# Selective scan block, two attention stages and batch normalisation over 32 images

A Trainium2 kernel in raw Bass, and a series of changes to it. Each change is traced through the code, then its result is given.

Each engine runs its own instruction stream, and the streams are ordered only by named semaphores, most of whose targets `wait` computes as `b * PER[name] + k`. For each of 32 images the scan takes 32 steps (16 states by two chunks of 512 columns): ScalarE makes the decays, VectorE runs `tensor_tensor_scan`, GpSimd combines products, and TensorE sums in `psY`. The attention of the previous image is interleaved with these steps as 16 tiles of 128 queries, two tiles to a group. A tile goes from scores in `psE` to exponentials in a two-slot `p` with sums in `rsum`, then through scaling by `rinv` and transposes in `psT` to `pt`, and `values` accumulates each group in `psA`. `attended` moves the group to `x2` or `fa`, and a last pass applies batch normalisation and adds the saved tensors.

## The inputs

The reference program's inputs, by name, type and shape:

~~~text
x: float32 [32, 128, 32, 32]
L0_conv_weight: float32 [4, 4, 32]
L0_conv_bias: float32 [4, 32]
L1_conv_ln_w: float32 [128]
L1_conv_ln_b: float32 [128]
L1_conv_W_in: float32 [512, 128]
L1_conv_conv_w: float32 [256, 4]
L1_conv_conv_b: float32 [256]
L1_conv_W_x: float32 [40, 256]
L1_conv_W_dt: float32 [256, 8]
L1_conv_b_dt: float32 [256]
L1_conv_A_log: float32 [256, 16]
L1_conv_Dp: float32 [256]
L1_conv_W_out: float32 [128, 256]
L2_conv_Wq: float32 [128, 128]
L2_conv_bq: float32 [128]
L2_conv_Wk: float32 [128, 128]
L2_conv_bk: float32 [128]
L2_conv_Wv: float32 [128, 128]
L2_conv_bv: float32 [128]
L2_conv_gamma: float32 [1]
L3_conv_theta_w: float32 [64, 128]
L3_conv_phi_w: float32 [64, 128]
L3_conv_conv_w: float32 [128, 128]
L3_conv_gamma: float32 [128]
L3_conv_beta: float32 [128]
~~~

## The kernel

This version passes the check below. Parts that the changes do not touch are left out, as marked.

~~~python
from contextlib import ExitStack
import concourse.bass as bass
from concourse import mybir
NB, C, HH, WW = 32, 128, 32, 32
L = HH * WW
F = C // 4
DI = 2 * C
NH = DI // C
NS = 16
KC = 4
DR = C // 16
CH = 512
NCH = L // CH
BCR = 2 * NS
NROW = 3 * BCR
TB = L // 128
HD = C // 2
STEPS = NCH * NS
TILES = TB
GT = 2
NG = 2 * TILES // GT
GL = GT * 128
EPS0, EPS_LN, EPS_BN = 1e-5, 1e-5, 1e-5
def build(nc, x, w0, b0, ln_w, ln_b, w_in, conv_w, conv_b, w_x, w_dt, b_dt, a_log, dp, w_out,
          w_q, b_q, w_k, b_k, w_v, b_v, gam, th_w, ph_w, cv_w, bn_g, bn_b, out):
    fp32, bf16 = mybir.dt.float32, mybir.dt.bfloat16
    ALU = mybir.AluOpType
    ACT = mybir.ActivationFunctionType
    AX = mybir.AxisListType.X
    ctx = ExitStack()
    with ctx:
        def sb(name, shape, dt=fp32):
            return ctx.enter_context(nc.sbuf_tensor(name, shape, dt))
        def pb(name, shape):
            return ctx.enter_context(nc.psum_tensor(name, shape, fp32))
        def sem(name):
            return ctx.enter_context(nc.semaphore(name))
        x2_dram = nc.dram_tensor("x2_scratch", [NB, C, L], fp32).ap()
        f_dram = nc.dram_tensor("f_scratch", [NB, C, L], fp32).ap()
        ident = sb("ident", [128, 128])
        mask32 = sb("mask32", [128, 32])
        sel = sb("sel", [128, BCR, 128], bf16)
# ... lines 43 to 90 left out
        da = sb("da", [128, 2, NH, CH])
        dbu = sb("dbu", [128, 2, NH, CH])
        hs = sb("hs", [128, 2, NH, CH])
        hlast = sb("hlast", [128, NS, NH])
        cs = sb("cs", [128, 2, CH])
        pa = sb("pa", [128, 2, NH, CH])
        pc = sb("pc", [128, NH, CH])
        x1 = sb("x1", [128, L])
        x1g = sb("x1g", [128, L])
        qa = sb("qa", [128, L])
        ka = sb("ka", [128, L])
        va = sb("va", [128, TB, C])
        p = sb("p", [128, 2, L])
        pt = sb("pt", [128, 2, TB, GL])
        fa = sb("fa", [128, L])
        x2 = sb("x2", [128, L])
        nm = sb("nm", [128, 2])
        rsum = sb("rsum", [128, 2])
        rinv = sb("rinv", [128, 2])
        bst = sb("bst", [128, NB, NG // 2, 6])
        mv = sb("mv", [128, 2])
        g = du
        fbuf = [t[:, :, :] for t in (delta, xc)] + [t[:, :, :, :].rearrange("p a h n -> p a (h n)") for t in (hs, da)]
        xbuf = [t[:, :, :] for t in (du, sz)] + [t[:, :, :, :].rearrange("p a h n -> p a (h n)") for t in (pa, dbu)]
        SLOTS = len(fbuf)
        ROUNDS = NB // (2 * SLOTS)
        psE = pb("psE", [128, 2, CH])
        psY = pb("psY", [128, NH, CH])
        psR = pb("psR", [128, CH])
        psT = pb("psT", [128, 2, CH])
        psA = pb("psA", [128, CH])
        def flat(t):
            return t[:, :, :].rearrange("p a n -> p (a n)")
        def split(t):
            return flat(t).rearrange("p (j n) -> p j n", j=TB)
        S = {}
        def s(name):
            if name not in S:
                S[name] = sem(name)
            return S[name]
        for name in ("weights_in", "consts_made", "setup_chain", "mean0", "stats_chain", "stats_act",
                     "st_centred", "st_turned", "st_copied", "st_gram",
                     "x_in", "xr_in0", "xr_in1", "x2_out", "f_out", "fin_chain", "fin_act", "pe_setup",
                     "fscaled", "fsum"):
            s(name)
        for k in range(4):
            s(f"xl{k}")
        for k in range(SLOTS):
            s(f"fl{k}")
            s(f"out{k}")
        PER = dict(
            cent_mm=NCH, xcen_ok=NCH, sq_ok=NCH, var_mm=NCH, lnv_ok=NCH, rs_ok=NCH, xn_ok=NCH,
            xi_mm=2 * NCH, xi_ok=2 * NCH, tap0=2 * NCH, conv=2 * (KC - 1) * NCH, z_mm=2 * NCH, z_ok=2 * NCH, xc_ok=2 * NCH,
            dbl_mm=NCH, dt_ok=NCH, hi_ok=NCH, r1_ok=NCH, midb_ok=NCH, mid_ok=NCH, r2_ok=NCH, low_ok=NCH,
            dpre_mm=2 * NCH, sp_abs=2 * NCH, sp_relu=2 * NCH, sp_exp=2 * NCH, sp_ln=2 * NCH,
            delta_ok=2 * NCH, du_ok=2 * NCH,
            b_mm=STEPS, c_mm=STEPS, dbu_ok=STEPS, c_ok=STEPS, da_ok=2 * STEPS, h_ok=2 * STEPS,
            hlast_ok=NS, prod=STEPS, pair=STEPS // 2, pair_mm=STEPS // 2, g_ok=NCH,
            x1_mm=NCH, x1_ok=NCH, x1g_ok=NCH,
            q_mm=1, k_mm=2, v_mm=2, q_ok=1, k_ok=2, v_ok=2,
            e_mm=16, nm_ok=16, p_ok=16, turn=32, pt_ok=32, rinv_ok=16, pn_ok=16, av_mm=NG,
            out_ok=NG, bn_ok=NG // 2,
        )
        for name in PER:
            s(name)
        def wait(eng, name, b, k):
            value = b * PER[name] + k
            if isinstance(value, int) and value <= 0:
                return
            eng.wait_ge(S[name], value)
        def at(eng, name, value):
            if isinstance(value, int) and value <= 0:
                return
            eng.wait_ge(S[name], value)
        PARAMS = [
            (w_in_t[:, :], w_in), (w_x_t[:, :, 0:BCR], w_x[:, :, DR:]), (w_x_t[:, :, BCR:2 * BCR], w_x[:, :, DR:]),
            (w_x_t[:, :, 2 * BCR:NROW], w_x[:, :, DR:]), (w_x_t[:, :, NROW:], w_x[:, :, 0:DR]),
            (w_dt_t[NROW:NROW + DR, :], w_dt), (w_out_t[:, :, :], w_out), (w_q_t[:, :], w_q), (w_k_t[:, :], w_k),
            (w_v_t[:, :], w_v), (th_r[:, :], th_w), (ph_r[:, :], ph_w), (cv_t[:, :], cv_w),
            (neg_a[:, :, :], a_log), (taps[:, :, :], conv_w), (w0s[:, :, :], w0),
            (c_b0, b0), (c_lnw, ln_w), (c_lnb, ln_b), (c_bq, b_q), (c_bk, b_k), (c_bv, b_v),
            (c_gam, gam.to_broadcast([128, 1])), (c_bng, bn_g), (c_bnb, bn_b), (c_cb, conv_b), (c_bdt, b_dt), (c_dp, dp),
        ]
        slots = [xin, xres, x1g, fa]
        centred = [x1, x2]
        turned = [qa[:, 0:CH], qa[:, CH:L]]
        TILE_AT = [6, 7, 11, 12, 13, 14, 15, 16]
        TILE_STEP = {16 * m + TILE_AT[t]: (m, t) for m in range(2) for t in range(TILES)}
        LATE = 4
        AT_C, AT_X, AT_Z, AT_P = 2, 5, 9, 11
        AT_R, AT_Q, AT_V = 3, 4, 6
        def cols(c):
            return slice(c * CH, (c + 1) * CH)
        mark = {}
        with nc.Block() as block:
            @block.gpsimd
            def _(pool):
                n = [0]
                def link(ins):
                    n[0] += 1
                    ins.then_inc(S["consts_made"], 1)
                    pool.wait_ge(S["consts_made"], n[0])
# ... lines 193 to 204 left out
                def front(fb, fc, r):
                    h = {AT_P + 3: 0, AT_P + 4: 1}.get(r)
                    if h is not None:
                        i = 2 * fc + h + 1
                        wait(pool, "sp_relu", fb, i)
                        wait(pool, "sp_ln", fb, i)
                        pool.tensor_tensor(delta[:, h, cols(fc)], delta[:, h, cols(fc)], sp_l[:, h, :], ALU.add
                                           ).then_inc(S["delta_ok"], 1)
                        wait(pool, "delta_ok", fb, i)
                        wait(pool, "xc_ok", fb, i)
                        wait(pool, "x1_mm", fb - 1, fc + 1)
                        pool.tensor_tensor(du[:, h, cols(fc)], delta[:, h, cols(fc)], xc[:, h, cols(fc)], ALU.mult
                                           ).then_inc(S["du_ok"], 1)
                def products(b, k):
# ... lines 219 to 230 left out
                    if k < NS:
                        pool.tensor_copy(hlast[:, k, :], hs[:, sl, :, CH - 1]).then_inc(S["hlast_ok"], 1)
                    if k % 2 == 1:
                        wait(pool, "prod", b, k + 1)
                        pool.tensor_tensor(pa[:, pair % 2, :, :], pa[:, pair % 2, :, :], pc[:, :, :], ALU.add
                                           ).then_inc(S["pair"], 1)
                def image(b, scan, more):
                    for c in range(NCH):
                        for r in range(NS):
                            if c == 0 and scan:
                                front(b, 1, r)
                            if c == 1 and more:
                                front(b + 1, 0, r)
                            if scan:
                                products(b, NS * c + r)
# ... lines 246 to 253 left out
            def _(dve):
                dve.wait_ge(S["weights_in"], 16 * len(PARAMS))
                dve.wait_ge(S["consts_made"], mark["consts"])
                dve.wait_ge(S["mean0"], 2)
                dve.tensor_scalar(c_nshift, c_mean, -1.0 / L, None, ALU.mult).then_inc(S["mean0"], 1)
                n = [0]
                def link(ins, name="stats_chain"):
# ... lines 261 to 292 left out
                def cov(i, j):
                    return q0[:, 5 * i + j:5 * i + j + 1]
                def mean(i):
                    return q0[:, 5 * i + 4:5 * i + 5]
                def low(i, j):
                    return q0[:, 20 + 4 * i + j:21 + 4 * i + j]
                def inv(i, j):
                    return q0[:, 36 + 4 * i + j:37 + 4 * i + j]
                def mix(k, i):
                    return q0[:, 52 + 4 * k + i:53 + 4 * k + i]
# ... lines 303 to 350 left out
                def front(fb, fc, r):
                    for h, t in {AT_X + 1: [(0, 1), (0, 2)], AT_X + 3: [(0, 3), (1, 1)],
                                 AT_X + 4: [(1, 2), (1, 3)]}.get(r, []):
                        wait(dve, "tap0", fb, NH * fc + h + 1)
                        wait(dve, "conv", fb, (KC - 1) * (NH * fc + h) + t - 1)
                        dve.scalar_tensor_tensor(out=xc[:, h, cols(fc)], in0=xi[:, h, fc * CH + t:fc * CH + t + CH],
                                                 scalar=taps[:, h, t:t + 1], in1=xc[:, h, cols(fc)],
                                                 op0=ALU.mult, op1=ALU.add).then_inc(S["conv"], 1)
                    if r == AT_Z + 2:
                        wait(dve, "r1_ok", fb, fc + 1)
                        dve.tensor_copy(mid[2 * BCR:NROW, :], rem[2 * BCR:NROW, 0, :]).then_inc(S["mid_ok"], 1)
                    if r == AT_Z + 3:
                        wait(dve, "mid_ok", fb, fc + 1)
                        dve.tensor_tensor(rem[2 * BCR:NROW, 1, :], rem[2 * BCR:NROW, 0, :], mid[2 * BCR:NROW, :],
                                          ALU.subtract).then_inc(S["r2_ok"], 1)
                    if r == AT_Z + 4:
                        wait(dve, "r2_ok", fb, fc + 1)
                        dve.tensor_copy(bc[2 * BCR:NROW, cols(fc)], rem[2 * BCR:NROW, 1, :]).then_inc(S["low_ok"], 1)
                def normed(fb, fc):
                    wait(dve, "rs_ok", fb, fc + 1)
                    wait(dve, "xcen_ok", fb, fc + 1)
                    dve.tensor_tensor(xn[:, :], xcen[:, :], rstd[:, :], ALU.mult).then_inc(S["xn_ok"], 1)
                def rows(fb, fc):
                    wait(dve, "dbl_mm", fb, fc + 1)
# ... lines 375 to 378 left out
                def inputs(b, k):
# ... lines 380 to 384 left out
                    dve.tensor_tensor(dbu[:, sl, :, :], psR[:, :].unsqueeze(1).to_broadcast([128, NH, CH]),
                                      du[:, :, cols(ch)], ALU.mult).then_inc(S["dbu_ok"], 1)
                def scans(b, k):
                    ch, n_ = divmod(k, NS)
                    sl = k % 2
                    wait(dve, "prod", b, k - 1)
                    wait(dve, "hlast_ok", b, min(k - 1, NS))
                    if ch:
                        wait(dve, "hlast_ok", b, n_ + 1)
                    wait(dve, "dbu_ok", b, k + 1)
                    for h in range(NH):
                        wait(dve, "da_ok", b, 2 * k + h + 1)
                        dve.tensor_tensor_scan(hs[:, sl, h, :], da[:, sl, h, :], dbu[:, sl, h, :],
                                               hlast[:, n_, h:h + 1] if ch else 0.0, ALU.mult, ALU.add
                                               ).then_inc(S["h_ok"], 1)
                def gate(b, ch):
                    wait(dve, "pair_mm", b, NS // 2 * (ch + 1))
                    dve.tensor_tensor(g[:, :, cols(ch)], psY[:, :, :], sz[:, :, cols(ch)], ALU.mult
                                      ).then_inc(S["g_ok"], 1)
                def normalise(a, o):
                    if o - 1 in TILE_STEP:
                        m, t = TILE_STEP[o - 1]
                        i = TILES * m + t
                        sl = i % 2
                        wait(dve, "p_ok", a, i + 1)
                        dve.reciprocal(rinv[:, sl:sl + 1], rsum[:, sl:sl + 1]).then_inc(S["rinv_ok"], 1)
                        wait(dve, "rinv_ok", a, i + 1)
                        dve.tensor_scalar(p[:, sl, :], p[:, sl, :], rinv[:, sl:sl + 1], None, ALU.mult
                                          ).then_inc(S["pn_ok"], 1)
                def query(a):
                    wait(dve, "q_mm", a, 1)
                    dve.tensor_scalar(qa[:, :], flat(psE), c_bq, None, ALU.add).then_inc(S["q_ok"], 1)
                def row_max(a, o):
                    if o in TILE_STEP:
                        m, t = TILE_STEP[o]
                        i = TILES * m + t
                        wait(dve, "e_mm", a, i + 1)
                        wait(dve, "p_ok", a, i - 1)
                        dve.tensor_reduce(nm[:, i % 2:i % 2 + 1], flat(psE), AX, ALU.max, negate=True
                                          ).then_inc(S["nm_ok"], 1)
                def attended(a, o):
                    if o - 3 in TILE_STEP and TILE_STEP[o - 3][1] % GT == GT - 1:
                        m, t = TILE_STEP[o - 3]
                        gq = t // GT
                        i = NG // 2 * m + gq
                        part = slice(gq * GL, (gq + 1) * GL)
                        wait(dve, "av_mm", a, i + 1)
                        if m == 0:
                            if gq == 0:
                                at(dve, "x2_out", a * 16)
                            wait(dve, "x1g_ok", a, NCH)
                            dve.scalar_tensor_tensor(out=x2[:, part], in0=psA[:, 0:GL], scalar=c_gam, in1=x1g[:, part],
                                                     op0=ALU.mult, op1=ALU.add).then_inc(S["out_ok"], 1)
                        else:
                            if gq == 0:
                                at(dve, "f_out", a * 16)
                            dve.tensor_copy(fa[:, part], psA[:, 0:GL]).then_inc(S["out_ok"], 1)
                            wait(dve, "out_ok", a, i + 1)
                            dve.bn_stats(bst[:, bass.ds(a, 1), gq, :].rearrange("p a s -> p (a s)"), fa[:, part]
                                         ).then_inc(S["bn_ok"], 1)
                def image(b, scan, more, att, late):
                    for c in range(NCH):
                        for r in range(NS):
                            k = NS * c + r
                            now = [(b - 1, k)] if att else []
                            if late and k < LATE:
                                now.append((b - 2, 2 * NS + k))
                            if scan:
                                inputs(b, k)
                            front_of = (b, 1) if c == 0 and scan else (b + 1, 0) if c == 1 and more else None
                            if front_of and r == AT_C + 3:
                                normed(*front_of)
                            if front_of and r == AT_Z + 2:
                                rows(*front_of)
                            for a, o in now:
                                normalise(a, o)
                            if att and k == 2:
                                gate(b - 1, 1)
                            if scan and k == NS + 2:
                                gate(b, 0)
                            if front_of and r == AT_Z:
                                front(*front_of, r)
                            if scan:
                                scans(b, k)
                            if att and k == AT_Q + 1:
                                query(b - 1)
                            if front_of and r != AT_Z:
                                front(*front_of, r)
                            for a, o in now:
                                row_max(a, o)
                                attended(a, o)
# ... lines 476 to 487 left out
                image(NB + 1, False, False, False, True)
                wait(dve, "bn_ok", NB, 0)
                n[0] = 0
                link(dve.bn_aggr(mv[:, :], bst[:, :, :, :].rearrange("p b q s -> p (b q s)")), "fin_chain")
# ... lines 492 to 497 left out
                def fin(i):
                    for k in range(SLOTS):
                        at(dve, "fscaled", i * SLOTS + k + 1)
                        dve.tensor_tensor(fbuf[k], fbuf[k], xbuf[k], ALU.add).then_inc(S["fsum"], 1)
                fin(0)
                with dve.Fori(1, ROUNDS) as i:
                    fin(i)
            @block.scalar
            def _(act):
                act.wait_ge(S["weights_in"], 16 * len(PARAMS))
                act.wait_ge(S["xl0"], 16)
                act.activation(x1[:, :], xin[:, :], ACT.Copy, accum_out=c_mean).then_inc(S["mean0"], 1)
                act.activation(neg_a[:, :, :], neg_a[:, :, :], ACT.Exp).then_inc(S["mean0"], 1)
                act.wait_ge(S["mean0"], 3)
# ... lines 512 to 526 left out
                def front(fb, fc, r):
                    if r == AT_C:
                        wait(act, "cent_mm", fb, fc + 1)
                        wait(act, "xn_ok", fb, fc)
                        act.activation(xcen[:, :], psT[:, 0, :], ACT.Identity, bias=c_cc).then_inc(S["xcen_ok"], 1)
                        act.activation(sq[:, :], psT[:, 0, :], ACT.Square, bias=c_cc).then_inc(S["sq_ok"], 1)
                    if r == AT_C + 2:
                        wait(act, "var_mm", fb, fc + 1)
                        act.activation(lnv[:, :], psE[:, 0, :], ACT.Ln, bias=c_v).then_inc(S["lnv_ok"], 1)
                        wait(act, "lnv_ok", fb, fc + 1)
                        act.activation(rstd[:, :], lnv[:, :], ACT.Exp, scale=-0.5).then_inc(S["rs_ok"], 1)
                    if r == AT_X:
                        for h in range(NH):
                            wait(act, "xi_mm", fb, 2 * fc + h + 1)
                            lo = KC - 1 + fc * CH
                            act.activation(xi[:, h, lo:lo + CH], psT[:, h, :], ACT.Identity, bias=c_wb[:, h:h + 1]
                                           ).then_inc(S["xi_ok"], 1)
                    if r in (AT_X, AT_X + 1):
                        h = r - AT_X
                        wait(act, "pair_mm", fb - 1, NS // 2 * (fc + 1))
                        wait(act, "xi_ok", fb, 2 * fc + h + 1)
                        act.activation(xc[:, h, cols(fc)], xi[:, h, fc * CH:fc * CH + CH], ACT.Identity,
                                       bias=c_cb[:, h:h + 1], scale=taps[:, h, 0:1]).then_inc(S["tap0"], 1)
                    if r == AT_Z:
                        for h in range(NH):
                            wait(act, "conv", fb, (KC - 1) * (NH * fc + h + 1))
                            act.activation(xc[:, h, cols(fc)], xc[:, h, cols(fc)], ACT.Silu).then_inc(S["xc_ok"], 1)
                        for h in range(NH):
                            wait(act, "z_mm", fb, 2 * fc + h + 1)
                            act.activation(sz[:, h, cols(fc)], psT[:, h, :], ACT.Silu, bias=c_wb[:, NH + h:NH + h + 1]
                                           ).then_inc(S["z_ok"], 1)
                    if r == AT_Z + 1:
                        wait(act, "dbl_mm", fb, fc + 1)
                        act.activation(bc[0:NROW, cols(fc)], psE[0:NROW, 0, :], ACT.Copy).then_inc(S["hi_ok"], 1)
                        act.preload_act_table_set("natural_log_exp_and_others")
                    if r in (AT_P, AT_P + 1):
                        h = r - AT_P
                        wait(act, "dpre_mm", fb, 2 * fc + h + 1)
                        act.activation(sp_e[:, h, :], psT[:, h, :], ACT.Abs, bias=c_bdt[:, h:h + 1]
                                       ).then_inc(S["sp_abs"], 1)
                        act.activation(delta[:, h, cols(fc)], psT[:, h, :], ACT.Relu, bias=c_bdt[:, h:h + 1]
                                       ).then_inc(S["sp_relu"], 1)
                    if r in (AT_P + 2, AT_P + 3):
                        h = r - AT_P - 2
                        wait(act, "sp_abs", fb, 2 * fc + h + 1)
                        act.activation(sp_e[:, h, :], sp_e[:, h, :], ACT.Exp, scale=-1.0).then_inc(S["sp_exp"], 1)
                        wait(act, "sp_exp", fb, 2 * fc + h + 1)
                        act.activation(sp_l[:, h, :], sp_e[:, h, :], ACT.Ln, bias=1.0).then_inc(S["sp_ln"], 1)
                def middle(fb, fc):
                    wait(act, "r1_ok", fb, fc + 1)
                    act.activation(bc[BCR:2 * BCR, cols(fc)], rem[BCR:2 * BCR, 0, :], ACT.Copy).then_inc(S["midb_ok"], 1)
                def decay(b, k):
                    ch, n = divmod(k, NS)
                    for h in range(NH):
                        if n == 0:
                            wait(act, "delta_ok", b, NH * ch + h + 1)
                        wait(act, "h_ok", b, 2 * (k - 2) + h + 1)
                        act.activation(da[:, k % 2, h, :], delta[:, h, cols(ch)], ACT.Exp,
                                       scale=neg_a[:, h, n:n + 1]).then_inc(S["da_ok"], 1)
                def c_row(b, k):
                    wait(act, "c_mm", b, k + 1)
                    wait(act, "prod", b, k - 1)
                    act.activation(cs[:, k % 2, :], psR[:, :], ACT.Copy).then_inc(S["c_ok"], 1)
                def turned_out(a, o):
                    if o - 1 in TILE_STEP:
                        m, t = TILE_STEP[o - 1]
                        i = TILES * m + t
                        for q in range(2):
                            wait(act, "turn", a, 2 * i + q + 1)
                            if t % GT == 0:
                                wait(act, "av_mm", a, i // GT - 1)
                            act.activation(pt[:, i // GT % 2, 4 * q:4 * q + 4, 128 * (t % GT):128 * (t % GT) + 128],
                                           psT[:, q, :].rearrange("p (j i) -> p j i", j=4), ACT.Copy
                                           ).then_inc(S["pt_ok"], 1)
                def key(a, m):
                    wait(act, "k_mm", a, m + 1)
                    if m == 0:
                        act.activation(ka[:, :], flat(psT), ACT.Identity, bias=c_bk).then_inc(S["k_ok"], 1)
                    else:
                        act.activation(ka[:, :], flat(psT), ACT.Copy).then_inc(S["k_ok"], 1)
                def value(a, m):
                    wait(act, "v_mm", a, m + 1)
                    act.activation(va[:, :, :], split(psT), ACT.Copy).then_inc(S["v_ok"], 1)
                def residual(b, ch):
                    wait(act, "x1_mm", b, ch + 1)
                    act.activation(x1[:, cols(ch)], psE[:, 1, :], ACT.Identity, bias=c_c0).then_inc(S["x1_ok"], 1)
                    wait(act, "out_ok", b - 1, NG // 4 * (ch + 1))
                    act.activation(x1g[:, cols(ch)], psE[:, 1, :], ACT.Identity, bias=c_c0g).then_inc(S["x1g_ok"], 1)
                def numer(a, o):
                    if o in TILE_STEP:
                        m, t = TILE_STEP[o]
                        i = TILES * m + t
                        wait(act, "nm_ok", a, i + 1)
                        wait(act, "turn", a, 2 * (i - 1))
                        act.activation(p[:, i % 2, :], flat(psE), ACT.Exp, bias=nm[:, i % 2:i % 2 + 1],
                                       accum_out=rsum[:, i % 2:i % 2 + 1]).then_inc(S["p_ok"], 1)
                BEFORE_DECAY = (AT_C + 2, AT_Z + 1, AT_P + 1)
                def image(b, scan, more, att, late):
                    for c in range(NCH):
                        for r in range(NS):
                            k = NS * c + r
                            now = [(b - 1, k)] if att else []
                            if late and k < LATE:
                                now.append((b - 2, 2 * NS + k))
                            front_of = (b, 1) if c == 0 and scan else (b + 1, 0) if c == 1 and more else None
                            if att and r == AT_Q + 1:
                                key(b - 1, c)
                            if scan:
                                c_row(b, k)
                            if att and r == AT_V + 1:
                                value(b - 1, c)
                            for a, o in now:
                                if r == 1:
                                    turned_out(a, o)
                            if front_of and r in BEFORE_DECAY:
                                front(*front_of, r)
                            if scan and (k < STEPS - 1 or more):
                                decay(*((b, k + 1) if k < STEPS - 1 else (b + 1, 0)))
                            if att and k == AT_R:
                                residual(b - 1, 1)
                            if scan and k == NS + AT_R:
                                residual(b, 0)
                            if front_of and r not in BEFORE_DECAY and r != AT_P:
                                front(*front_of, r)
                            if front_of and r == AT_Z + 2:
                                middle(*front_of)
                            for a, o in now:
                                if r != 1:
                                    turned_out(a, o)
                            for a, o in now:
                                numer(a, o)
                            if front_of and r == AT_P:
                                front(*front_of, r)
                for r in range(NS):
                    front(0, 0, r)
                    if r == AT_Z + 1:
                        middle(0, 0)
# ... lines 664 to 674 left out
                def images(dram, i, k):
                    return dram[bass.ds(2 * (i * SLOTS + k), 2), :, :].rearrange("a c l -> c a l")
# ... lines 677 to 683 left out
                def store(i, k):
                    at(act, "fsum", i * SLOTS + k + 1)
                    act.dma_start(images(out, i, k), fbuf[k]).then_inc(S[f"out{k}"], 16)
# ... lines 687 to 690 left out
            def _(pe):
                def mm(dst, lhsT, rhs, start=True, stop=True):
                    return pe.matmul(dst, lhsT, rhs, start=start, stop=stop)
                def wide(dst, lhsT, rhs, rows=128):
# ... lines 695 to 699 left out
                for e in range(4):
                    last = mm(psY[:, 0, e:e + 1], w_in_t[:, 128 * e:128 * e + 128], c_lnb)
                mm(psA[:, 0:C], ph_r[:, :], th_r[:, :]).then_inc(S["pe_setup"], 1)
                def st_turn(m, k, q):
                    at(pe, "st_centred", m + 1)
                    at(pe, "st_copied", 2 * (m - 1) + q + 1)
                    for j in range(4):
                        last = pe.transpose(psT[:, q, 128 * j:128 * j + 128],
                                            centred[k][:, (4 * q + j) * 128:(4 * q + j + 1) * 128], ident[:, :])
                    last.then_inc(S["st_turned"], 1)
                def st_gram(m, q, start=False, stop=False):
                    at(pe, "st_copied", 2 * m + q + 1)
                    for j in range(4):
                        blk = turned[q][:, 128 * j:128 * j + 128]
                        last = mm(psR[:, 0:128], blk, blk, start=start and j == 0, stop=stop and j == 3)
                    last.then_inc(S["st_gram"], 1)
                def stat(m, k, start=False):
                    for q in range(2):
# ... lines 718 to 728 left out
                for i in range(4):
                    last = mm(psT[0:32, 0, 5 * i:5 * i + 5], ident[:, 32 * i:32 * i + 32], dcov[:, :])
                last.then_inc(S["pe_setup"], 1)
                pe.wait_ge(S["stats_chain"], mark["mixed"])
                for k in range(4):
                    last = mm(psT[32 * k:32 * k + 32, 1, 0:4], ident[0:32, 0:32], q0[:, 52 + 4 * k:56 + 4 * k])
                last.then_inc(S["pe_setup"], 1)
                pe.wait_ge(S["stats_chain"], mark["m0"])
                pe.transpose(psY[:, 1, 0:128], m0[:, :], ident[:, :])
                mm(psY[:, 0, 0:1], m0[:, :], c_mean).then_inc(S["pe_setup"], 1)
                pe.wait_ge(S["stats_chain"], mark["m0_rows"])
                mm(psT[:, 0, 0:128], m0_rows[:, :], cent[:, :])
                mm(psT[:, 1, 0:1], cent[:, :], c_c0).then_inc(S["pe_setup"], 1)
                pe.wait_ge(S["stats_chain"], mark["m0_done"])
                def front(what, fb, fc, att):
                    if what == "centre":
                        at(pe, "x_in", 16 * (fb + 1))
                        wait(pe, "sp_relu", fb, 2 * fc)
                        if att:
                            wait(pe, "pt_ok", *att["turned7"])
                        mm(psT[:, 0, :], m0c[:, :], xin[:, cols(fc)]).then_inc(S["cent_mm"], 1)
                    if what == "gates":
                        if att:
                            wait(pe, "pt_ok", *att["turned1"])
                        else:
                            wait(pe, "xi_ok", fb, 2 * fc + 2)
                        for h in range(NH):
                            mm(psT[:, h, :], w_in_t[:, DI + C * h:DI + C * h + C], xn[:, :]).then_inc(S["z_mm"], 1)
                    if what == "steps":
                        wait(pe, "dt_ok", fb, fc + 1)
                        wait(pe, "z_ok", fb, 2 * fc + 2)
                        for h in range(NH):
                            mm(psT[:, h, :], w_dt_t[NROW:NROW + DR, C * h:C * h + C], dts[NROW:NROW + DR, :]
                               ).then_inc(S["dpre_mm"], 1)
                    if what == "variance":
                        wait(pe, "sq_ok", fb, fc + 1)
                        if att:
                            wait(pe, "p_ok", *att["tile7"])
                        mm(psE[:, 0, :], avg[:, :], sq[:, :]).then_inc(S["var_mm"], 1)
                    if what == "inner":
                        wait(pe, "xn_ok", fb, fc + 1)
                        if att:
                            wait(pe, "k_ok", *att["k"])
                        for h in range(NH):
                            mm(psT[:, h, :], w_in_t[:, C * h:C * h + C], xn[:, :]).then_inc(S["xi_mm"], 1)
                    if what == "rows":
                        wait(pe, "xc_ok", fb, 2 * fc + 2)
                        if att:
                            wait(pe, "p_ok", *att["tile1"])
                        for h in range(NH):
                            last = mm(psE[0:NROW + DR, 0, :], w_x_t[:, h, :], xc[:, h, cols(fc)],
                                      start=(h == 0), stop=(h == NH - 1))
                        last.then_inc(S["dbl_mm"], 1)
                def b_row(b, k):
                    ch, n_ = divmod(k, NS)
# ... lines 784 to 786 left out
                    wait(pe, "c_ok", b, k)
                    mm(psR[:, :], sel[0:NROW, n_, :], bc[0:NROW, cols(ch)]).then_inc(S["b_mm"], 1)
                def c_row(b, k):
                    ch, n_ = divmod(k, NS)
                    wait(pe, "dbu_ok", b, k + 1)
                    mm(psR[:, :], sel[0:NROW, NS + n_, :], bc[0:NROW, cols(ch)]).then_inc(S["c_mm"], 1)
                def sum_states(b, k):
                    pr, h = k // 2 - 1, k % 2
# ... lines 795 to 799 left out
                    if h == 1:
                        last.then_inc(S["pair_mm"], 1)
                def skip_term(b, ch, h):
                    wait(pe, "xc_ok", b, NH * ch + h + 1)
                    mm(psY[:, h, :], dp_diag[:, h, :], xc[:, h, cols(ch)], start=False, stop=False)
                def residual(b, ch, front, late):
                    wait(pe, "g_ok", b, ch + 1)
                    at(pe, f"xr_in{ch}", 16 * (b + 1))
                    if late:
                        wait(pe, "p_ok", *late)
                    mm(psE[:, 1, :], m0[:, :], xres[:, cols(ch)], stop=False)
                    for h in range(NH):
                        last = mm(psE[:, 1, :], w_out_t[:, h, :], g[:, h, cols(ch)], start=False, stop=(h == NH - 1))
                    last.then_inc(S["x1_mm"], 1)
                def energy(a, m, t, front, scan):
                    i = TILES * m + t
                    queries = (qa, x2)[m]
                    if t == 0:
                        wait(pe, "q_ok", a, 1)
                        wait(pe, "k_ok", a, m + 1)
                        if m == 1 and front:
                            wait(pe, "lnv_ok", front[0], front[1] + 1)
                        if m == 1 and scan:
                            wait(pe, "x1g_ok", a + 1, 1)
                    if t == 2 and front:
                        for name in ("hi_ok", "dt_ok", "r1_ok"):
                            wait(pe, name, front[0], front[1] + 1)
                    wait(pe, "p_ok", a, i)
                    for c in range(NCH):
                        last = mm(psE[:, c, :], queries[:, 128 * t:128 * t + 128], ka[:, cols(c)])
                    last.then_inc(S["e_mm"], 1)
                def turn(a, m, t, front):
                    i = TILES * m + t
                    wait(pe, "pn_ok", a, i + 1)
                    if t == 0:
                        wait(pe, "v_ok", a, m + 1)
                    if t == 2 and front:
                        wait(pe, "sp_relu", front[0], 2 * front[1] + 2)
                    for q in range(2):
                        wait(pe, "pt_ok", a, 2 * (i - 1) + q + 1)
                        for j in range(4):
                            last = pe.transpose(psT[:, q, 128 * j:128 * j + 128],
                                                p[:, i % 2, (4 * q + j) * 128:(4 * q + j + 1) * 128], ident[:, :])
                        last.then_inc(S["turn"], 1)
                def values(a, m, t, half):
                    i = (TILES * m + t) // GT
                    if half == 0:
                        wait(pe, "out_ok", a, i)
                    wait(pe, "pt_ok", a, 2 * GT * (i + 1) - 1 + half)
                    for j in range(TB // 2 * half, TB // 2 * (half + 1)):
                        last = mm(psA[:, 0:GL], va[:, j, :], pt[:, i % 2, j, :], start=(j == 0), stop=(j == TB - 1))
                    if half:
                        last.then_inc(S["av_mm"], 1)
                def project(a, m, c, front, other):
                    if m == 0:
                        wait(pe, "x1_ok", a, c + 1)
                    else:
                        wait(pe, "out_ok", a, (c + 1) * NG // 4)
                    if c == 0 and m == 0 and other:
                        wait(pe, "pt_ok", a - 1, 4 * TILES)
                    if m == 1:
                        wait(pe, "pt_ok", a, 2 * TILES)
                    last = mm(psT[:, c, :], (w_k_t, tp_t)[m][:, :], (x1, x2)[m][:, cols(c)])
                    if c == NCH - 1:
                        last.then_inc(S["k_mm"], 1)
                    if m == 0:
                        if c == 0 and front:
                            wait(pe, "lnv_ok", front[0], front[1] + 1)
                        if c == 1:
                            wait(pe, "x1g_ok", a, NCH)
                        last = mm(psE[:, c, :], w_q_t[:, :], x1[:, cols(c)])
                        if c == NCH - 1:
                            last.then_inc(S["q_mm"], 1)
                def project_values(a, m, front):
                    if front:
                        wait(pe, "xi_ok", front[0], 2 * front[1] + 2)
                    wait(pe, "k_ok", a, m + 1)
                    src, w = ((x1, w_v_t), (x2, cv_t))[m]
                    for j in range(TB):
                        last = mm(split(psT)[:, j, :], src[:, 128 * j:128 * j + 128], w[:, :])
                    last.then_inc(S["v_mm"], 1)
                ORDER = [
                    ("weigh", "energy", "turn add"),
# ... lines 883 to 898 left out
                FRONT = ("centre", "variance", "inner", "gates", "rows", "steps")
# ... lines 900 to 970 left out
            def _(sp):
# ... lines 972 to 983 left out
                def load_x(b):
                    sp.dma_start(xin[:, :], x[bass.ds(b, 1), :, :].rearrange("a c l -> c (a l)")).then_inc(S["x_in"], 16)
# ... lines 986 to 988 left out
                def image(b, scan, more, att, late):
                    if late:
                        wait(sp, "bn_ok", b - 2, NG // 2)
                        sp.dma_start(f_dram[bass.ds(b - 2, 1), :, :].rearrange("a c l -> c (a l)"), fa[:, :]
                                     ).then_inc(S["f_out"], 16)
                    if att and scan:
                        wait(sp, "x1_mm", b - 1, 2)
                        load_residual(b, 1)
                    if more:
                        wait(sp, "cent_mm", b, 2)
                        load_x(b + 1)
                    if scan:
                        wait(sp, "x1_mm", b, 1)
                        if more:
                            load_residual(b + 1, 0)
                    if att:
                        wait(sp, "out_ok", b - 1, NG // 2)
                        sp.dma_start(x2_dram[bass.ds(b - 1, 1), :, :].rearrange("a c l -> c (a l)"), x2[:, :]
                                     ).then_inc(S["x2_out"], 16)
                def images(dram, i, k):
                    return dram[bass.ds(2 * (i * SLOTS + k), 2), :, :].rearrange("a c l -> c a l")
# ... lines 1010 to 1034 left out
def kernel(x, L0_conv_weight, L0_conv_bias, L1_conv_ln_w, L1_conv_ln_b, L1_conv_W_in, L1_conv_conv_w, L1_conv_conv_b,
# ... lines 1036 to 1041 left out
    def col(v):
        return np.asarray(v).reshape(C, 1)
    def halves(v):
        v = np.asarray(v).reshape(NH, C, -1).transpose(1, 0, 2)
        return v
# ... lines 1047 to 1059 left out
    aps = {k: nc.dram_tensor(k, v.shape, mybir.dt.from_np(v.dtype), kind="ExternalInput").ap() for k, v in arrays.items()}
    out = nc.dram_tensor("out", (NB, C, L), mybir.dt.float32, kind="ExternalOutput").ap()
# ... lines 1062 to 1065 left out
~~~

## The check

Each version is built for the chip and then run in the instruction-level simulator with its race detector on. The run must end, and the outputs must be finite and agree with the reference within bounds. A version can fail by a data race (a PSUM bank conflict among them), a semaphore race, a deadlock, NaN or inf, wrong values, a read of memory that it has not written, or a refusal by the build. The simulator fills memory that was never written with NaN and refuses most reads of bytes that still belong to an earlier tile.

## Change 1, to the kernel above

This one passes the check and is taken as given; a later change starts from it.

~~~diff
--- before.py
+++ after.py
@@ -106,7 +106,8 @@
         x2 = sb("x2", [128, L])
         nm = sb("nm", [128, 2])
         rsum = sb("rsum", [128, 2])
-        rinv = sb("rinv", [128, 2])
+        rb = sb("rb", [128, GL])
+        rinv = sb("rinv", [128, 2 * GT])
         bst = sb("bst", [128, NB, NG // 2, 6])
         mv = sb("mv", [128, 2])
         g = du
@@ -147,9 +148,9 @@
             b_mm=STEPS, c_mm=STEPS, dbu_ok=STEPS, c_ok=STEPS, da_ok=2 * STEPS, h_ok=2 * STEPS,
             hlast_ok=NS, prod=STEPS, pair=STEPS // 2, pair_mm=STEPS // 2, g_ok=NCH,
             x1_mm=NCH, x1_ok=NCH, x1g_ok=NCH,
-            q_mm=1, k_mm=2, v_mm=2, q_ok=1, k_ok=2, v_ok=2,
-            e_mm=16, nm_ok=16, p_ok=16, turn=32, pt_ok=32, rinv_ok=16, pn_ok=16, av_mm=NG,
-            out_ok=NG, bn_ok=NG // 2,
+            rb_ok=NG, q_mm=1, k_mm=2, v_mm=2, q_ok=1, k_ok=2, v_ok=2,
+            e_mm=16, nm_ok=16, p_ok=16, turn=32, pt_ok=32, rinv_ok=16, av_mm=NG,
+            scaled=NG // 2, out_ok=NG, bn_ok=NG // 2,
         )
         for name in PER:
             s(name)
@@ -406,11 +407,10 @@
                         m, t = TILE_STEP[o - 1]
                         i = TILES * m + t
                         sl = i % 2
+                        rs = i % (2 * GT)
                         wait(dve, "p_ok", a, i + 1)
-                        dve.reciprocal(rinv[:, sl:sl + 1], rsum[:, sl:sl + 1]).then_inc(S["rinv_ok"], 1)
-                        wait(dve, "rinv_ok", a, i + 1)
-                        dve.tensor_scalar(p[:, sl, :], p[:, sl, :], rinv[:, sl:sl + 1], None, ALU.mult
-                                          ).then_inc(S["pn_ok"], 1)
+                        wait(dve, "av_mm", a, i // GT - 1)
+                        dve.reciprocal(rinv[:, rs:rs + 1], rsum[:, sl:sl + 1]).then_inc(S["rinv_ok"], 1)
                 def query(a):
                     wait(dve, "q_mm", a, 1)
                     dve.tensor_scalar(qa[:, :], flat(psE), c_bq, None, ALU.add).then_inc(S["q_ok"], 1)
@@ -429,16 +429,20 @@
                         i = NG // 2 * m + gq
                         part = slice(gq * GL, (gq + 1) * GL)
                         wait(dve, "av_mm", a, i + 1)
+                        wait(dve, "rb_ok", a, i + 1)
                         if m == 0:
                             if gq == 0:
                                 at(dve, "x2_out", a * 16)
                             wait(dve, "x1g_ok", a, NCH)
-                            dve.scalar_tensor_tensor(out=x2[:, part], in0=psA[:, 0:GL], scalar=c_gam, in1=x1g[:, part],
-                                                     op0=ALU.mult, op1=ALU.add).then_inc(S["out_ok"], 1)
+                            dve.scalar_tensor_tensor(out=psA[:, 0:GL], in0=psA[:, 0:GL], scalar=c_gam, in1=rb[:, :],
+                                                     op0=ALU.mult, op1=ALU.mult).then_inc(S["scaled"], 1)
+                            wait(dve, "scaled", a, gq + 1)
+                            dve.tensor_tensor(x2[:, part], psA[:, 0:GL], x1g[:, part], ALU.add).then_inc(S["out_ok"], 1)
                         else:
                             if gq == 0:
                                 at(dve, "f_out", a * 16)
-                            dve.tensor_copy(fa[:, part], psA[:, 0:GL]).then_inc(S["out_ok"], 1)
+                            dve.tensor_tensor(fa[:, part], psA[:, 0:GL], rb[:, :], ALU.mult
+                                              ).then_inc(S["out_ok"], 1)
                             wait(dve, "out_ok", a, i + 1)
                             dve.bn_stats(bst[:, bass.ds(a, 1), gq, :].rearrange("p a s -> p (a s)"), fa[:, part]
                                          ).then_inc(S["bn_ok"], 1)
@@ -618,8 +622,16 @@
                         i = TILES * m + t
                         wait(act, "nm_ok", a, i + 1)
                         wait(act, "turn", a, 2 * (i - 1))
+                        wait(act, "rinv_ok", a, i - 1)
                         act.activation(p[:, i % 2, :], flat(psE), ACT.Exp, bias=nm[:, i % 2:i % 2 + 1],
                                        accum_out=rsum[:, i % 2:i % 2 + 1]).then_inc(S["p_ok"], 1)
+                def spread(a, o):
+                    if o - 3 in TILE_STEP and TILE_STEP[o - 3][1] % GT == GT - 1:
+                        m, t = TILE_STEP[o - 3]
+                        i = NG // 2 * m + t // GT
+                        wait(act, "av_mm", a, i + 1)
+                        wait(act, "out_ok", a, i)
+                        act.activation(rb[:, :], psA[:, GL:2 * GL], ACT.Copy).then_inc(S["rb_ok"], 1)
                 BEFORE_DECAY = (AT_C + 2, AT_Z + 1, AT_P + 1)
                 def image(b, scan, more, att, late):
                     for c in range(NCH):
@@ -642,6 +654,8 @@
                                 front(*front_of, r)
                             if scan and (k < STEPS - 1 or more):
                                 decay(*((b, k + 1) if k < STEPS - 1 else (b + 1, 0)))
+                            for a, o in now:
+                                spread(a, o)
                             if att and k == AT_R:
                                 residual(b - 1, 1)
                             if scan and k == NS + AT_R:
@@ -830,7 +844,7 @@
                     last.then_inc(S["e_mm"], 1)
                 def turn(a, m, t, front):
                     i = TILES * m + t
-                    wait(pe, "pn_ok", a, i + 1)
+                    wait(pe, "p_ok", a, i + 1)
                     if t == 0:
                         wait(pe, "v_ok", a, m + 1)
                     if t == 2 and front:
@@ -849,6 +863,11 @@
                     for j in range(TB // 2 * half, TB // 2 * (half + 1)):
                         last = mm(psA[:, 0:GL], va[:, j, :], pt[:, i % 2, j, :], start=(j == 0), stop=(j == TB - 1))
                     if half:
+                        wait(pe, "rinv_ok", a, GT * (i + 1))
+                        for u in range(GT):
+                            rs = (GT * i + u) % (2 * GT)
+                            last = mm(psA[:, GL + 128 * u:GL + 128 * u + 128], rinv[:, rs:rs + 1].to_broadcast([128, 128]),
+                                      ident[:, :])
                         last.then_inc(S["av_mm"], 1)
                 def project(a, m, c, front, other):
                     if m == 0:
~~~

## Change 2, to the kernel above

~~~diff
--- before.py
+++ after.py
@@ -106,7 +106,7 @@
         x2 = sb("x2", [128, L])
         nm = sb("nm", [128, 2])
         rsum = sb("rsum", [128, 2])
-        rinv = sb("rinv", [128, 2])
+        rinv = sb("rinv", [128, 2 * GT])
         bst = sb("bst", [128, NB, NG // 2, 6])
         mv = sb("mv", [128, 2])
         g = du
@@ -618,6 +618,7 @@
                         i = TILES * m + t
                         wait(act, "nm_ok", a, i + 1)
                         wait(act, "turn", a, 2 * (i - 1))
+                        wait(act, "rinv_ok", a, i - 1)
                         act.activation(p[:, i % 2, :], flat(psE), ACT.Exp, bias=nm[:, i % 2:i % 2 + 1],
                                        accum_out=rsum[:, i % 2:i % 2 + 1]).then_inc(S["p_ok"], 1)
                 BEFORE_DECAY = (AT_C + 2, AT_Z + 1, AT_P + 1)
@@ -830,7 +831,7 @@
                     last.then_inc(S["e_mm"], 1)
                 def turn(a, m, t, front):
                     i = TILES * m + t
-                    wait(pe, "pn_ok", a, i + 1)
+                    wait(pe, "p_ok", a, i + 1)
                     if t == 0:
                         wait(pe, "v_ok", a, m + 1)
                     if t == 2 and front:
~~~

The change makes `turn` wait on `p_ok` instead of `pn_ok`, widens `rinv` to `2 * GT` columns, and adds a `rinv_ok` wait to `numer`. Two things are to be checked: whether the scaling of `p[:, sl, :]` in `normalise` is ordered before the transposes in `turn` that read it, and whether `numer` rewrites a slot of `p` and `rsum` only after `normalise` has finished with it.

In `normalise`, VectorE waits for `p_ok` i + 1, takes the reciprocal, waits for `rinv_ok` i + 1 and then rewrites `p[:, sl, :]` in place, posting `pn_ok`. In `turn`, TensorE now also waits for `p_ok` i + 1 and transposes the same slot. A single increment, from the Exp in `numer`, releases both engines. The other waits of `turn` are `v_ok` at t == 0, `sp_relu` at t == 2, and `pt_ok` of the preceding tile; for the first tile of image 0 only `v_ok` applies, a ScalarE copy unrelated to the scaling. No printed line waits on `pn_ok` any more, so the transposes can read raw or half-scaled weights.

`numer` for tile i waits for `rinv_ok` i - 1, which covers the reciprocal of tile i - 2, the only reader of that `rsum` column. For `p`, it waits for `nm_ok` i + 1, and `row_max` of tile i stands behind the scaling of tile i - 2 in VectorE's strict FIFO queue. The extra `rinv` columns are untouched, since `sl` is `i % 2`.

The unordered pair is the VectorE write and the TensorE read of `p`, already at the first tile.

Verdict: it fails with a data race.

Result: the version failed with a data race.

~~~text
RaceCondition: Single-core race (core 0)
READ(p) without proper synchronization with prior op WRITE(p) which is DVE instruction #403, but this READ is only synchronized with DVE instructions through #401.
Prior Instruction I-2000 : DVE TensorScalarPtr wait:S[rinv_ok]>=1 out=[dt.float32@p_set:[[2048, 128], [1, 1024]]] in=[dt.float32@p_set:[[2048, 128], [1, 1024]], dt.float32@rinv_set:[[4, 128], [1, 1]]] op0=AluOpType.mult reverse0=False op1=AluOpType.bypass reverse1=False apply_transpose=False is_tensor_scalar_addr=False is_scalar_tensor_tensor=False is_tensor_tensor_scan=False negate_second_output=False  update:S[pn_ok]++1
[cut]
~~~

## Change 3, on top of change 1

~~~diff
--- before.py
+++ after.py
@@ -429,7 +429,6 @@
                         i = NG // 2 * m + gq
                         part = slice(gq * GL, (gq + 1) * GL)
                         wait(dve, "av_mm", a, i + 1)
-                        wait(dve, "rb_ok", a, i + 1)
                         if m == 0:
                             if gq == 0:
                                 at(dve, "x2_out", a * 16)
~~~

The change removes the wait on `rb_ok` from `attended`, leaving its wait on `av_mm` and the later waits of each branch. Two things are to be checked: whether the copy into `rb` by `spread` is complete before `attended` multiplies by `rb`, and whether the read of `psA[:, GL:2 * GL]` in `spread` and the accesses to `psA[:, 0:GL]` in `attended` are kept apart within their bank.

`spread` on ScalarE waits for `av_mm` i + 1 and `out_ok` i, then writes `rb`. `attended` on VectorE now waits for `av_mm` i + 1, and in the m == 0 branch for `x2_out` and `x1g_ok`. For image 0 the `x2_out` target is 0 and `at` skips it; `x1g_ok` comes from `residual`, not from `spread`. One `av_mm` increment therefore releases the ScalarE copy and the VectorE multiply together. For the first group no earlier instruction has written `rb`, so `scalar_tensor_tensor` with `in1=rb[:, :]` can read memory that was never written. For later groups it could take the previous group's factors.

`psA` is [128, 512] in fp32, exactly one 2 KiB bank. `spread` reads columns 256 to 511 while `attended` reads and, in the m == 0 branch, rewrites columns 0 to 255 of that bank, and no remaining wait separates them. The Trainium skill's PSUM page calls two engines on one bank and quadrant at once a collision even at disjoint columns, so this is a second fault.

Both lie in the very first VectorE instruction of `attended`: nothing makes it wait for the copy, so its operand `rb` can still be unwritten when it starts.

Verdict: it reads memory that it has not written, or goes out of bounds.

Result: the version read memory that it had not written, or went out of bounds.

~~~text
RuntimeError: Attempt to read data for sbuf tensor rb (id: 71) accessed memory that's uninitialized
~~~

## Change 4, to the kernel above

~~~diff
--- before.py
+++ after.py
@@ -830,7 +830,7 @@
                     last.then_inc(S["e_mm"], 1)
                 def turn(a, m, t, front):
                     i = TILES * m + t
-                    wait(pe, "pn_ok", a, i + 1)
+                    wait(pe, "p_ok", a, i + 1)
                     if t == 0:
                         wait(pe, "v_ok", a, m + 1)
                     if t == 2 and front:
~~~

The change makes `turn` wait on `p_ok` for its tile where it waited on `pn_ok`, and leaves `normalise` and `numer` as printed. Two things are to be checked: whether `numer` writes a slot of `p` and `rsum` only after `normalise` has finished with that slot's previous tile, and whether the transposes in `turn` read `p[:, i % 2, :]` only after `normalise` has scaled it.

`numer` for tile i writes `p` slot and `rsum` column `i % 2`, last used by tile i - 2. Its waits are `nm_ok` i + 1 and `turn` 2 * (i - 1). The second no longer implies the scaling of tile i - 2, since `turn` has dropped `pn_ok`. The first still helps: `image` calls `normalise` before `row_max` in each step, so `row_max` of tile i stands in VectorE's strict FIFO queue behind the reciprocal, the `rinv_ok` wait and the scaling of tile i - 2. The slot is reused in order.

The scaling in `normalise` rewrites `p[:, sl, :]` after `p_ok` i + 1 and a further wait for its own reciprocal. The transposes in `turn` read that slot after the same `p_ok` i + 1. At the first tile of image 0 their only other effective wait is `v_ok`, posted by ScalarE's copy into `va`; `pt_ok` has a target of zero or less.

So the Exp completes and posts `p_ok`; VectorE begins the reciprocal; TensorE may already be reading `p` while the multiply is still to come. No semaphore joins `pn_ok` to that read. The write and the read of `p` race.

Verdict: it fails with a data race.

Result: the version failed with a data race.

~~~text
RaceCondition: Single-core race (core 0)
READ(p) without proper synchronization with prior op WRITE(p) which is DVE instruction #403, but this READ is only synchronized with DVE instructions through #401.
Prior Instruction I-2000 : DVE TensorScalarPtr wait:S[rinv_ok]>=1 out=[dt.float32@p_set:[[2048, 128], [1, 1024]]] in=[dt.float32@p_set:[[2048, 128], [1, 1024]], dt.float32@rinv_set:[[2, 128], [1, 1]]] op0=AluOpType.mult reverse0=False op1=AluOpType.bypass reverse1=False apply_transpose=False is_tensor_scalar_addr=False is_scalar_tensor_tensor=False is_tensor_tensor_scan=False negate_second_output=False  update:S[pn_ok]++1
[cut]
~~~
